# Reordering the start-up groups of the first layer across the ScalarE, VectorE and TensorE streams

A Trainium2 kernel in raw Bass, reviewed for correctness before it was run.

## The reference

~~~python
import numpy as np
import jax
import jax.numpy as jnp
def _softmax(x, axis=-1):
    return jax.nn.softmax(x, axis=axis)
def _gelu(x):
    return jax.nn.gelu(x, approximate=True)
def _silu(x):
    return jax.nn.silu(x)
def _sigmoid(x):
    return jax.nn.sigmoid(x)
def _layernorm(x, axis=-1, eps=1e-05):
    m = jnp.mean(x, axis=axis, keepdims=True)
    v = jnp.var(x, axis=axis, keepdims=True)
    return (x - m) / jnp.sqrt(v + eps)
def _scatter_add(tgt, idx, src, axis=0):
    return tgt.at[idx].add(src)
def _segment_sum(src, seg, n):
    return jax.ops.segment_sum(src, seg, n)
kernel_name = 'mk_cond_resid_d2_seqx_r4_969e3c'
def setup_inputs(seed: int=0):
    np.random.seed(seed)
    _w = jnp.asarray
    def _rec_inputs():
        import jax
        import jax.numpy as jnp
        _rk = jax.random.key(seed)
        x = -0.0005207 + 1.001 * jax.random.normal(jax.random.fold_in(_rk, 1), (2, 1024, 256), jnp.float32)
        _lenS = 1024 - jax.random.randint(jax.random.fold_in(_rk, 7), (2,), 0, max(1, 1024 // 4) + 1, jnp.int32)
        _lenS2 = 1024 - jax.random.randint(jax.random.fold_in(_rk, 8), (2,), 0, max(1, 1024 // 4) + 1, jnp.int32)
        fside_Bx8_0 = jax.random.uniform(jax.random.fold_in(_rk, 11), (2, 8), jnp.float32, 0.0, 0.556406)
        condB_sharedgateprob = jax.random.uniform(jax.random.fold_in(_rk, 12), (2,), jnp.float32, 0.0, 0.794948)
        itok_B_0_2 = jax.random.randint(jax.random.fold_in(_rk, 13), (2,), 0, 3, jnp.int32)
        return (x, fside_Bx8_0, condB_sharedgateprob, itok_B_0_2)
    x, fside_Bx8_0, condB_sharedgateprob, itok_B_0_2 = _rec_inputs()
    def _L0_cond_setup():
        import jax, jax.numpy as jnp
        import numpy as np
        E, B, S, D, F = (8, 2, 256, 256, 1024)
        key = jax.random.key(seed)
        ks = jax.random.split(key, 9)
        sc_d = 1.0 / np.sqrt(D)
        sc_f = 1.0 / np.sqrt(F)
        hidden_states = jax.random.normal(ks[0], (B, S, D), dtype=jnp.float32)
        gating_probs = jax.nn.softmax(jax.random.normal(ks[1], (B, E), dtype=jnp.float32), axis=-1)
        shared_gate_prob = jax.nn.sigmoid(jax.random.normal(ks[2], (B, 1), dtype=jnp.float32))
        Wg = jax.random.normal(ks[3], (E, D, F), dtype=jnp.float32) * sc_d
        Wu = jax.random.normal(ks[4], (E, D, F), dtype=jnp.float32) * sc_d
        Wd = jax.random.normal(ks[5], (E, F, D), dtype=jnp.float32) * sc_f
        Sg = jax.random.normal(ks[6], (D, F), dtype=jnp.float32) * sc_d
        Su = jax.random.normal(ks[7], (D, F), dtype=jnp.float32) * sc_d
        Sd = jax.random.normal(ks[8], (F, D), dtype=jnp.float32) * sc_f
        return {'hidden_states': hidden_states, 'gating_probs': gating_probs, 'shared_gate_prob': shared_gate_prob, 'Wg': Wg, 'Wu': Wu, 'Wd': Wd, 'Sg': Sg, 'Su': Su, 'Sd': Sd}
    _L0_cond_all = _L0_cond_setup()
    _L0_cond_in = {k: v for k, v in _L0_cond_all.items() if k in ('Wg', 'Wu', 'Wd', 'Sg', 'Su', 'Sd')}
    del _L0_cond_all
    def _L1_cond_setup():
        import jax, jax.numpy as jnp
        import numpy as np
        NEG_INF = -1e+30
        key = jax.random.key(seed)
        k1, k2, k3, k4, k5 = jax.random.split(key, 5)
        B, S, D, A = (16, 256, 256, 64)
        hidden = jax.random.normal(k1, (B, S, D), dtype=jnp.float32)
        W1 = jax.random.normal(k2, (D, A), dtype=jnp.float32) / np.sqrt(D)
        b1 = jax.random.normal(k3, (A,), dtype=jnp.float32) * 0.01
        v = jax.random.normal(k4, (A,), dtype=jnp.float32) / np.sqrt(A)
        prompt_type_ids = jax.random.randint(k5, (B,), 0, 3, dtype=jnp.int32)
        return {'hidden': hidden, 'W1': W1, 'b1': b1, 'v': v, 'prompt_type_ids': prompt_type_ids}
    _L1_cond_all = _L1_cond_setup()
    _L1_cond_in = {k: v for k, v in _L1_cond_all.items() if k in ('W1', 'b1', 'v')}
    del _L1_cond_all
    return {'x': x, 'fside_Bx8_0': fside_Bx8_0, 'condB_sharedgateprob': condB_sharedgateprob, 'itok_B_0_2': itok_B_0_2, 'L0_cond_Wg': _L0_cond_in['Wg'], 'L0_cond_Wu': _L0_cond_in['Wu'], 'L0_cond_Wd': _L0_cond_in['Wd'], 'L0_cond_Sg': _L0_cond_in['Sg'], 'L0_cond_Su': _L0_cond_in['Su'], 'L0_cond_Sd': _L0_cond_in['Sd'], 'L1_cond_W1': _L1_cond_in['W1'], 'L1_cond_b1': _L1_cond_in['b1'], 'L1_cond_v': _L1_cond_in['v']}
def reference(x, fside_Bx8_0, condB_sharedgateprob, itok_B_0_2, L0_cond_Wg, L0_cond_Wu, L0_cond_Wd, L0_cond_Sg, L0_cond_Su, L0_cond_Sd, L1_cond_W1, L1_cond_b1, L1_cond_v):
    import jax
    import jax.numpy as jnp
    def _L0_cond_ref(hidden_states, gating_probs, shared_gate_prob, Wg, Wu, Wd, Sg, Su, Sd):
        import jax, jax.numpy as jnp
        import numpy as np
        E, B, S, D, F = (8, 2, 256, 256, 1024)
        h = hidden_states
        g = jnp.einsum('bsd,edf->ebsf', h, Wg)
        u = jnp.einsum('bsd,edf->ebsf', h, Wu)
        expert_outs = jnp.einsum('ebsf,efd->ebsd', jax.nn.silu(g) * u, Wd)
        expert_output = jnp.einsum('be,ebsd->bsd', gating_probs, expert_outs)
        shared = jnp.einsum('bsf,fd->bsd', jax.nn.silu(h @ Sg) * (h @ Su), Sd)
        sg = shared_gate_prob[:, :, None]
        return (1.0 - sg) * expert_output + sg * shared
    def _L1_cond_ref(hidden, W1, b1, v, prompt_type_ids):
        import jax, jax.numpy as jnp
        import numpy as np
        NEG_INF = -1e+30
        B, S, D = hidden.shape
        attn_in = jnp.tanh(jnp.einsum('bsd,da->bsa', hidden, W1) + b1)
        scores = jnp.einsum('bsa,a->bs', attn_in, v)
        idx = jnp.arange(S)
        j = idx[:, None]
        l = idx[None, :]
        prefix_m = l <= j
        postfix_m = l >= j
        cloze_m = l != j
        pt = prompt_type_ids[:, None, None]
        mask = jnp.where(pt == 0, prefix_m[None], jnp.where(pt == 1, postfix_m[None], cloze_m[None]))
        masked_scores = jnp.where(mask, scores[:, None, :], NEG_INF)
        p = jax.nn.softmax(masked_scores, axis=-1)
        cnt = jnp.sum(mask, axis=-1).astype(hidden.dtype)
        pooled = jnp.einsum('bjl,bld->bjd', p, hidden) / cnt[..., None]
        return pooled
    x = x + _L0_cond_ref(x, fside_Bx8_0, condB_sharedgateprob[:, None], L0_cond_Wg, L0_cond_Wu, L0_cond_Wd, L0_cond_Sg, L0_cond_Su, L0_cond_Sd)
    x = x + _L1_cond_ref(x, L1_cond_W1, L1_cond_b1, L1_cond_v, itok_B_0_2)
    return x
_drawn_inputs = setup_inputs
def setup_inputs(seed=0):
    import zlib
    import numpy as np
    out = dict(_drawn_inputs(seed))
    spreads = {}
    factors = {'L1_cond_W1': 19.605, 'L1_cond_b1': 64.0, 'L1_cond_v': 38.561}
    for name, (base, spread) in spreads.items():
        noise = np.random.default_rng([zlib.crc32(name.encode()), seed]).standard_normal(out[name].shape)
        drawn = base * np.exp(spread * noise) if base else spread * noise
        out[name] = jnp.asarray(drawn.astype(out[name].dtype))
    for name, factor in factors.items():
        out[name] = (out[name] * factor).astype(out[name].dtype)
    return out
~~~

## The kernel before

This version passed the check below.

Parts that the change does not touch are left out, as marked.

~~~python
import itertools
from contextlib import ExitStack
from math import prod
import concourse.bass as bass
from concourse import mybir
F32 = mybir.dt.float32
F32R = mybir.dt.float32r
I32 = mybir.dt.int32
ALU = mybir.AluOpType
ACT = mybir.ActivationFunctionType
AX_X = mybir.AxisListType.X
P = 128
BANK = 512
NEG_INF = -1e30
XQ = {1: 0, 2: 1, 7: 2, 6: 3, 4: 4, 5: 5, 3: 6}
WQ = {1: 0, 2: 1, 3: 2, 5: 3, 7: 4, 6: 5, 4: 6}
NP = 7
def cond_resid_kernel(nc, x, fside, shared_gate, prompt_type, Wg, Wu, Wd, Sg, Su, Sd, W1, b1, v, out):
    B, S, D = x.shape
    E, _, F = Wg.shape
    A = W1.shape[1]
    KD = D // P
    NT = S // BANK
    NJ = S // P
    NEXP = E + 1
    FT = F // P
    PAIR = 2
    LAG = 2
    HB = LAG + 1
    WR = 3
    DR = 3
    DN = 8
    RAWS = 2
    RAWD = 3
    JB = BANK // D
    NB = NJ // JB
    PIECE = 2
    CUT = 32
    XA = D + 2
    LANES = (0, 32, 64, 96)
    LANE = 32
    uses = [(e, f) for e in range(NEXP) for f in range(FT)]
    NU = len(uses)
    groups = [(b, n, n == 0, n == NU - 1) for b in range(B) for n in range(NU)]
    NG = len(groups)
# ... lines 46 to 48 left out
    SPS = NU // PAIR - 1
    KEEP = 3
# ... lines 51 to 53 left out
    with ExitStack() as ctx:
# ... lines 55 to 62 left out
        def bank(name):
            return ctx.enter_context(nc.psum_tensor(name, [P, BANK], F32))
        def banks(name, n):
            return ctx.enter_context(nc.psum_tensor(name, [P, n, BANK], F32))
        def sem(name):
            return ctx.enter_context(nc.semaphore(name))
# ... lines 69 to 110 left out
        LIES = {"a11": [(5, 6)], "s3": [(7, 8)], "s2": [(14, 17)],
# ... lines 112 to 211 left out
        wq_kept = nc.dram_tensor("wq_kept", [NU, P, 2, NP, P], F32, kind="Internal").ap()
        wd_kept = nc.dram_tensor("wd_kept", [NU // PAIR, P, 2, DN, P], F32, kind="Internal").ap()
# ... lines 214 to 230 left out
        xT_done = sem("xT_done")
        xT_copied = sem("xT_copied")
        xT_own = sem("xT_own")
        s_done = [sem(f"s_done{b}") for b in range(B)]
        w0_stored = sem("w0_stored")
        xs_hi_done = [sem(f"xs_hi_done{b}") for b in range(B)]
        xs_split = [sem(f"xs_split{b}") for b in range(B)]
        staged_g = [sem(f"staged_g{s}") for s in range(RAWS)]
        staged_u = [sem(f"staged_u{s}") for s in range(RAWS)]
# ... lines 240 to 322 left out
        HEAD = 2
        BLOCKS = ("blkmax", "diag", "before", "after")
        JOINS = ("max1", "max2")
        CARRIED = ("carg", "cmax")
        EDIAG = ("ediag",)
        MAXIMA = ("neg", "negr", "negl", "neg0", "neg1")
        dve_steps(0, *BLOCKS, *CARRIED, "earg", "bias", *JOINS, *MAXIMA[:4], "parg0", "neg1", "parg1", *EDIAG)
        PARTS = {0: (range(0, 1), range(1, 2), range(2, 4), range(4, 6), range(6, 8)),
                 1: [range(j, j + HEAD) for j in range(0, NJ, HEAD)]}
        SCALED = (1, 1)
        BY_ACT = [SCALED[0] * NJ + j for j in PARTS[SCALED[0]][SCALED[1]]]
# ... lines 334 to 344 left out
        ADD_AT = end_of_b[0] + LAG + 1
# ... lines 346 to 352 left out
        COL = e_ps[:, 0:NJ]
        ROW = [ps[:, 0:P] for ps in (g_ps, acc[0][NT - 1])]
        BLK = [ps[:, 0:NJ] for ps in (e_ps, v_ps[0])]
        MAXB = [[e_ps, e_ps], [acc[d][NT - 1] for d in range(KD)]]
        SUM = [ps[:, 0:XA] for ps in (v_ps[1], g_ps)]
        POOLED_PAIR = [acc_of[0], v_both]
        POOLED = [acc[0][0], acc[1][0], *v_ps]
# ... lines 360 to 364 left out
        ABOUT = {"a11": 0, "a12": 2, "s4": 3, "s1": 4, "s3": 5, "s2": 6, "a22": 7}
# ... lines 366 to 368 left out
        P_BANK = {"a11": acc[0][0][:], "s3": acc[1][0][:], "s2": acc[0][1][:]}
        TURN = acc[1][1][:]
        LAST = [[g_ps[:], v_ps[0]], [acc[0][1], e_ps[:]]]
        ATT = [[e_ps[:]], [acc[1][1][:, 0:BANK // 2], acc[1][0][:, 0:BANK // 2]]]
        TURNS = ("a22", "a12", "s1", "s4")
# ... lines 374 to 378 left out
        FIRST_TURN, LAST_TURN = NU + 2, NG - 1
# ... lines 380 to 384 left out
        CONST_STEPS = 6 + 6 + 12 + 4 + 6 + 6 + 2 + B * (6 + 6 + 3)
        SQ = {5: 0, 7: 1, 6: 2, 3: 3}
        X1_AT = 20
        BLOCK = {1: (0, 0), 2: (0, 1), 4: (1, 1)}
        ROUNDED = ((1, 2, 0, 4, 5, 7, 6, 3), (1, 2, 7, 6, 4, 5, 3))
        COPIED = (1, 2, 4)
# ... lines 391 to 416 left out
        MOVES = list(itertools.product(range(KD), range(P // CUT), range(P // CUT)))
# ... lines 418 to 512 left out
        def _(pool):
# ... lines 514 to 747 left out
            for b in range(B):
# ... lines 749 to 751 left out
                if b == 0:
                    for p in range(SPS):
# ... lines 754 to 781 left out
                        elif p in X1_SPLIT:
                            if p == X1_SPLIT[0]:
                                pool.wait_ge(x1_moved[0], len(MOVES) * 16)
                                pool.wait_ge(x1_ones, 1)
                                pool.wait_ge(dve_l1, DVE_L1["neg1", 0])
                            k = X1_SPLIT.index(p)
                            split_x1(NB // 2 + k // 2, k % 2)
                    assert steps[0] == CONST_STEPS
                    join()
            pool.wait_ge(p_done[3], NG)
            pool.wait_ge(x1_ones, B)
            pool.wait_ge(diag_zeroed, B)
# ... lines 794 to 815 left out
        def _(act):
# ... lines 817 to 821 left out
            def copy_xT(b, *blocks):
                for t, k in blocks:
                    act.wait_ge(xT_done, (b * NT + t) * KD + k + 1)
                    nc.scalar.activation(xT[:, b, k, t * BANK:(t + 1) * BANK], acc[k][t][:],
                                         ACT.Copy).then_inc(xT_copied, 1)
            def round_x(b, q):
                if (b, q) == (1, ROUNDED[1][0]):
                    act.wait_ge(w0_stored, 16)
                if q in SQ:
# ... lines 831 to 835 left out
                nc.scalar.activation(xs_hi[b][:, XQ[q], :], x_source(b, q), ACT.Copy).then_inc(xs_hi_done[b], 1)
            def round_w(n):
                act.wait_ge(t_step, sums_made(n))
                if n == 2:
# ... lines 840 to 854 left out
            def round_td(k):
                act.wait_ge(td_step, 3 * (k + 1))
                nc.scalar.activation(wd[:, k % DR, 0, 4:DN, :], raw_d[k % RAWD][:, 4:DN, :],
                                     ACT.Copy).then_inc(td_hi_done, 1)
            def seed(i):
                act.wait_ge(p_done[1], i + 1)
                if i >= NU + 2:
# ... lines 862 to 867 left out
            def gate_first(i):
# ... lines 869 to 871 left out
                nc.scalar.activation(silu0[:, i % 2, :], g_ps[:], ACT.Silu).then_inc(silu0_done, 1)
            def keep_p7(i):
                act.wait_ge(p_done[7], i + 1)
                if i > 1:
                    act.wait_ge(up1_done, i - 1)
                nc.scalar.activation(p7_sb[:], e_ps[:], ACT.Copy).then_inc(p7_copied, 1)
            def keep_v(i):
                act.wait_ge(p_done[6], i + 1)
                if i > 1:
                    act.wait_ge(gate1_done, i - 1)
                nc.scalar.activation(v_part[:], v_ps[i % 2][:], ACT.Copy).then_inc(v_copied, 1)
            def gate_second(i):
                if i == 0:
                    act.wait_ge(p_done[4], 1)
# ... lines 886 to 888 left out
                nc.scalar.activation(silu1[:], gate1[:] if i else e_ps[:], ACT.Silu).then_inc(silu1_done, 1)
            def round_h(t, i):
                act.wait_ge(h_done[t], i + 1)
                if i >= HB:
# ... lines 893 to 958 left out
                    src = carry[b][:, j * P:(j + 1) * P]
                    if b == 0:
                        act.wait_ge(max_copied, n + 1)
                    else:
                        act.wait_ge(max_done, b * NT + n + 1)
                        src = MAXB[b][n][:, at]
                    nc.scalar.activation(carry[b][:, j * P:(j + 1) * P], src, ACT.Exp,
                                         bias=carry_bias[:, b, j:j + 1]).then_inc(carry_exp, 1)
            def round_carry(b, n):
                half = slice(n * BANK, (n + 1) * BANK)
                act.wait_ge(carry_exp, b * NJ + (n + 1) * BANK // P)
                act.wait_ge(max_done, (b + 1) * NT)
                nc.scalar.activation(carry_r[b][:, half], carry[b][:, half], ACT.Copy,
                                     scale=carry_sign[:, 0:1]).then_inc(carry_rounded, 1)
            def exp_probs(b, blocks):
                act.wait_ge(col_ready, b + 1)
                for j in blocks:
                    n, at = j * P // BANK, slice(j * P % BANK, j * P % BANK + P)
                    src = probT[b][:, j, :]
                    if b == 0:
                        act.wait_ge(dve_l1, DVE_L1[f"parg{n}", b])
                    else:
                        act.wait_ge(mask_added, n + 1)
                        src = MAXB[b][n][:, at]
                    nc.scalar.activation(probT[b][:, j, :], src, ACT.Exp,
                                         bias=score_col[:, b, j:j + 1]).then_inc(prob_done, 1)
            def first_bank(k):
                if k == 0:
                    tanh(0, 0)
                elif k == 1:
                    copy_col(0)
                elif k in (6, 7):
                    copy_max(k - 6)
            def second_bank(k):
                if k == 1:
                    copy_row(0)
            round_x(0, 1)
            round_x(0, 2)
            act.wait_ge(xT_done, KD + 1)
            nc.scalar.activation(X21[0], acc[0][1][:], ACT.Copy).then_inc(xs_hi_done[0], 1)
            act.wait_ge(xs_split[0], 1)
            copy_xT(0, BLOCK[1])
            round_x(0, 4)
            act.wait_ge(staged_g[0], 16)
            nc.scalar.activation(weights(1)[0][:, 0:2, :], raw[:, 0, 1:3, P:PAIR * P], ACT.Copy).then_inc(gu1_hi_done, 1)
            act.wait_ge(xs_split[0], 2)
            copy_xT(0, BLOCK[2])
            gate_first(0)
            round_x(0, 5)
            act.wait_ge(xs_split[0], ROUNDED[0].index(4) + 1)
            copy_xT(0, BLOCK[4])
            round_x(0, 7)
            round_w(1)
            seed(1)
            round_x(0, 6)
            gate_second(0)
            round_w(2)
            keep_p7(1)
            gate_first(1)
            round_h(0, 0)
            keep_v(1)
            round_x(0, 3)
            seed(2)
            round_w(3)
            gate_second(1)
            keep_p7(2)
            gate_first(2)
            round_h(1, 0)
            keep_v(2)
            round_h(0, 1)
            seed(3)
            round_h(1, 1)
            ROUND_X1 = {X1_AT + 8 + 2 * k: (q,) for k, q in enumerate(ROUNDED[1])}
            for i in range(PAIR, NU):
                if i > PAIR:
                    seed(i + 1)
                gate_second(i)
                if i == PAIR:
                    round_w(4)
                gate_first(i + 1)
                round_h(1, i)
                keep_p7(i + 1)
                round_h(0, i)
                keep_v(i + 1)
                if i in round_at:
                    round_w(round_at[i])
                for q in ROUND_X1.get(i, ()):
                    round_x(1, q)
                if i == PAIR:
                    round_td(0)
                if i % PAIR:
                    round_td(i // PAIR)
                else:
                    round_d(i // PAIR)
            def even(i, p):
                if p:
                    round_c("s1", p - 1)
                    round_c("s2", p - 1)
                seed(i + 1)
                gate_second(i)
                first_bank(L1_STEP.get(i))
                if p:
                    round_c("s4", p - 1)
                gate_first(i + 1)
                if p == SPS:
                    round_c("s3", p)
                keep_p7(i + 1)
                round_c("a11", p)
                keep_v(i + 1)
                second_bank(L1_STEP.get(i))
            def odd(i, p):
                if p < SPS:
                    round_c("s3", p)
                if i + 1 < NG:
                    seed(i + 1)
                if p == SPS:
                    act.wait_ge(c_used["a11"], SPS)
                    nc.scalar.activation(res[:], P_BANK["a11"], ACT.Copy).then_inc(p1_kept, 1)
                gate_second(i)
                if i + 1 < NG:
                    gate_first(i + 1)
                round_c("a22", p)
                if i + 1 < NG:
                    keep_p7(i + 1)
                round_c("a12", p)
                if i + 1 < NG:
                    keep_v(i + 1)
            for p in range(SPS + 1):
                even(NU + p * PAIR, p)
                odd(NU + p * PAIR + 1, p)
            halves = [range(n * BANK // P, (n + 1) * BANK // P) for n in range(NT)]
            exp_blocks(0)
            for n in range(NT):
                exp_carry(0, halves[n])
                round_carry(0, n)
                exp_probs(0, halves[n])
            act.wait_ge(c_used["s4"], SPS)
            act.wait_ge(prob_done, NJ)
            copy_sum(0)
            tanh(1, 0)
# ... lines 1099 to 1113 left out
            act.wait_ge(dve_l1, DVE_L1[f"rden{blocks.start}", b])
            act.wait_ge(pool_done, b * NJ + blocks.stop)
            for i in blocks:
                nc.scalar.activation(x2[:, b, i, :], POOLED[i % len(POOLED)][:, 0:D], ACT.Copy,
                                     scale=rden[:, b, i:i + 1]).then_inc(scaled, 1)
        @block.vector
        def _(dve):
            nc.vector.memset(blank[:].bitcast(F32), 0.0).then_inc(blank_ready, 1)
            def half_of(b, t, k):
                return xT[:, b, k, t * BANK:(t + 1) * BANK]
            def combine_x(b, q):
                a11, a12, a21, a22 = (half_of(b, t, k) for t in range(NT) for k in range(KD))
                if b:
                    dve.wait_ge(xs_split[0], len(ROUNDED[0]))
                    dve.wait_ge(x_turned, KD * NT)
                dst = sum_of(b, q)
                if q == 5:
                    ins = nc.vector.scalar_tensor_tensor(out=dst, in0=a22 if b else acc[1][1][:], scalar=-1.0, in1=a21,
                                                         op0=ALU.mult, op1=ALU.subtract)
                elif q == 7:
                    ins = nc.vector.tensor_tensor(dst, a11, a21 if b else acc[0][1][:], ALU.subtract)
                elif q == 6:
                    dve.wait_ge(s_done[b], SQ[5] + 1)
                    ins = nc.vector.scalar_tensor_tensor(out=dst, in0=sum_of(b, 5), scalar=-1.0, in1=a11,
                                                         op0=ALU.mult, op1=ALU.subtract)
                else:
                    dve.wait_ge(s_done[b], SQ[6] + 1)
                    ins = nc.vector.tensor_tensor(dst, a12, sum_of(b, 6), ALU.subtract)
                ins.then_inc(s_done[b], 1)
            def turn_x(k, t):
                half = slice(t * BANK, (t + 1) * BANK)
                dve.wait_ge(x_cut_loaded[k], P // CUT * 16)
                nc.vector.transpose(xT[:, 1, k, half], x_cut[:, k, half]).then_inc(x_turned, 1)
            def rest_x(b, q):
                dve.wait_ge(xs_hi_done[b], ROUNDED[b].index(q) + 1)
                nc.vector.tensor_tensor(xs_lo[b][:, XQ[q], :], x_source(b, q),
                                        xs_hi[b][:, XQ[q], :].bitcast(F32), ALU.subtract).then_inc(xs_split[b], 1)
            def rest_w(n):
                dve.wait_ge(gu_hi_done, n)
                hi, lo = weights(n)
                s, j = n // PAIR % RAWS, n % PAIR
                part = slice(2 if n == 1 else 0, NP)
                nc.vector.tensor_tensor(lo[:, part, :], raw[:, s, 1 + part.start:8, j * P:(j + 1) * P],
                                        hi[:, part, :].bitcast(F32), ALU.subtract).then_inc(gu_split, 1)
            rest_x(0, 1)
            rest_x(0, 2)
            dve.wait_ge(xs_hi_done[0], ROUNDED[0].index(0) + 1)
            nc.vector.tensor_copy(half_of(0, 1, 0), acc[0][1][:]).then_inc(xT_own, 1)
            nc.vector.tensor_tensor(X21[1], acc[0][1][:], X21[0].bitcast(F32), ALU.subtract).then_inc(xs_split[0], 1)
            dve.wait_ge(xs_hi_done[0], ROUNDED[0].index(4) + 1)
            dve.wait_ge(xT_own, 1)
            combine_x(0, 5)
            rest_x(0, 4)
            dve.wait_ge(gu1_hi_done, 1)
            nc.vector.tensor_tensor(weights(1)[1][:, 0:2, :], raw[:, 0, 1:3, P:PAIR * P],
                                    weights(1)[0][:, 0:2, :].bitcast(F32), ALU.subtract).then_inc(gu1_split, 1)
            dve.wait_ge(xT_copied, COPIED.index(1) + 1)
            dve.wait_ge(xs_split[0], ROUNDED[0].index(0) + 1)
            combine_x(0, 7)
            rest_x(0, 5)
            combine_x(0, 6)
            rest_x(0, 7)
            rest_w(1)
            rest_x(0, 6)
            COMBINE_X1 = {X1_AT + 2 * k: (q,) for k, q in enumerate(SQ)}
            TURN_X1 = {X1_AT - 8 + 2 * k * NT + 2 * t: (k, t) for k in range(KD) for t in range(NT)}
            REST_X1 = {X1_AT + 9 + 2 * k: (q,) for k, q in enumerate(ROUNDED[1])}
            def gate_of(i):
                b, n = groups[i][:2]
                e = uses[n][0]
                return gates[:, b, e:e + 1]
            def second_gate(i):
                dve.wait_ge(p_done[4], i + 1)
                dve.wait_ge(v_copied, i)
                if i:
                    dve.wait_ge(silu1_done, i)
                nc.vector.tensor_tensor(gate1[:], e_ps[:], v_part[:], ALU.add).then_inc(gate1_done, 1)
            def second_up(i):
                dve.wait_ge(p_done[5], i + 1)
                dve.wait_ge(p7_copied, i)
                if 1 <= i <= PAIR:
                    dve.wait_ge(h_done[1], i)
                nc.vector.tensor_tensor(up1[:], v_ps[i % 2][:], p7_sb[:], ALU.add).then_inc(up1_done, 1)
            def hidden_second(i):
                dve.wait_ge(silu1_done, i + 1)
                if i:
                    dve.wait_ge(up1_done, i)
                else:
                    dve.wait_ge(p_done[3], 1)
                if i >= NU:
                    r, p = i - NU, (i - NU) // PAIR
                    if i == NU:
                        dve.wait_ge(gu_split, NU - 1)
                        dve.wait_ge(gu0_split, 3)
                        dve.wait_ge(d_split, NU)
                        dve.wait_ge(td_split, NU // PAIR)
                    if r % PAIR == 0:
                        dst = a21[p % 2]
                        if p >= 2:
                            dve.wait_ge(c_split["s1"], p - 1)
                    else:
                        dst = a_own
                        dve.wait_ge(c_split["a11"], p + 1)
                        if p < SPS:
                            dve.wait_ge(sum_made["s3"], p + 1)
                else:
                    dst = h1
                    if i:
                        dve.wait_ge(h_split[1], i)
                    else:
                        dve.wait_ge(gate_step, 3)
                nc.vector.scalar_tensor_tensor(out=dst[:], in0=silu1[:], scalar=gate_of(i), in1=up1[:] if i else UP0_BANK[:],
# ... lines 1226 to 1252 left out
            def empty(i):
# ... lines 1254 to 1260 left out
                nc.vector.tensor_tensor(dst, TURN, dst, ALU.add).then_inc(emptied, 1)
            def rest_h(t, i):
                dve.wait_ge(h_hi_done[t], i + 1)
                nc.vector.tensor_tensor(h_lo[t][:, i % HB, :], h_of(t, i), h_hi[t][:, i % HB, :].bitcast(F32),
# ... lines 1265 to 1357 left out
                    e_diag[b][:, :, 0:3 * NJ:NJ], e_blk[:, b, :].unsqueeze(2).broadcast_to([P, NJ, 3]),
                    zero[:, 0:1].unsqueeze(2).broadcast_to([P, NJ, 3]), ALU.add))
            def turn_x1(b, k, t):
                tok = slice(t * BANK, (t + 1) * BANK)
                dve.wait_ge(acc_read[t], KD * (b + 1))
                nc.vector.transpose(x1_cut[b][:, k, :, t * NJ // NT:(t + 1) * NJ // NT, :].rearrange("p c j d -> p j c d"),
                                    xT[:, b, k, tok].rearrange("p (j c d) -> p j c d", c=P // CUT, d=CUT)
                                    ).then_inc(x1_turned[b], 1)
            def rest_sum(b):
                dve.wait_ge(sum_rounded, b + 1)
                nc.vector.scalar_tensor_tensor(out=blk_sum[:, b, :], in0=SUM[b], scalar=low_sum[:, 0:1],
                                               in1=blk_sum[:, b, :].bitcast(F32), op0=ALU.mult,
                                               op1=ALU.add).then_inc(sum_copied, 1)
            def finish(b, *parts):
                for k in parts:
                    blocks = PARTS[b][k]
                    j, n = blocks.start, b * NJ + blocks.start
                    some, at = slice(j, blocks.stop), slice(j % HEAD, j % HEAD + len(blocks))
                    pair = POOLED_PAIR[n // HEAD % len(POOLED_PAIR)]
                    dve.wait_ge(pool_done, b * NJ + blocks.stop)
                    step_done(f"den{j}", b, nc.vector.tensor_tensor(den[:, b, some], pair[:, at, D], cnt[:, b, some],
                                                                    ALU.mult))
                    after_step(f"den{j}", b)
                    step_done(f"rden{j}", b, nc.vector.reciprocal(rden[:, b, some], den[:, b, some]))
                    if (b, k) == SCALED:
                        continue
                    after_step(f"rden{j}", b)
                    for i in blocks:
                        nc.vector.scalar_tensor_tensor(out=x2[:, b, i, :], in0=pair[:, i % HEAD, 0:D],
                                                       scalar=rden[:, b, i:i + 1], in1=x1[b][:, i, 0:D],
                                                       op0=ALU.mult, op1=ALU.add).then_inc(out_done, 1)
            def second_layer(k):
                if k == 1:
                    dve.wait_ge(const_step, CONST_STEPS)
                    block_maxima(0)
                elif k == 2:
                    maxima_beside(0)
                elif k == 3:
                    carry_biases(0)
                    max_joins(0)
                elif k == 4:
                    negative_maxima(0)
                    negative_parts(0)
                elif k in (5, 6):
                    spread_out(0, k - 5)
            def second_layer_bank(k):
                if k == 3:
                    carried_maxima(0)
                    block_args(0)
                elif k in (6, 7):
                    prob_args(0, k - 6)
            hidden_first(0)
            rest_w(2)
            dve.wait_ge(xT_copied, COPIED.index(2) + 1)
            combine_x(0, 3)
            rest_h(0, 0)
            second_gate(1)
            hidden_second(0)
            second_up(1)
            rest_x(0, 3)
            rest_w(3)
            hidden_first(1)
            rest_h(1, 0)
            rest_h(0, 1)
            hidden_second(1)
            second_up(2)
            second_gate(2)
            for i in range(PAIR, NU):
                if i == PAIR:
                    rest_h(1, 1)
                else:
                    second_gate(i)
                    second_up(i)
                hidden_second(i)
                if i - 1 in round_at:
                    rest_w(round_at[i - 1])
                hidden_first(i)
                rest_h(1, i)
                rest_h(0, i)
                if i in TURN_X1:
                    turn_x(*TURN_X1[i])
                for q in COMBINE_X1.get(i, ()):
                    combine_x(1, q)
                for q in REST_X1.get(i, ()):
                    rest_x(1, q)
            def even(i, p):
                second_gate(i)
                if i == ADD_AT:
                    add_acc(1)
                empty(i - 1)
                second_up(i)
                hidden_second(i)
                second_layer_bank(L1_STEP.get(i))
                if p == 0:
                    c12, c22 = into("s4", 1), into("s1", 1)
                    nc.vector.tensor_tensor(c12, c12, c22, ALU.subtract).then_inc(x_less, 1)
                else:
                    rest_c("s1", p - 1)
                    rest_c("s2", p - 1)
                hidden_first(i)
                if p:
                    rest_c("s4", p - 1)
                if p == SPS:
                    rest_c("s3", p)
                rest_c("a11", p)
                second_layer(L1_STEP.get(i))
            def odd(i, p):
                second_gate(i)
                empty(i - 1)
                second_up(i)
                hidden_second(i)
                if p == 0:
                    add_acc(0)
                rest_c("s3", p)
# ... lines 1472 to 1476 left out
            def last_odd(i, p):
                second_gate(i)
                second_up(i)
                hidden_second(i)
                empty(i - 1)
                dve.wait_ge(p1_kept, 1)
# ... lines 1483 to 1498 left out
            for p in range(SPS):
                even(NU + p * PAIR, p)
                odd(NU + p * PAIR + 1, p)
            even(NG - PAIR, SPS)
            last_odd(NG - 1, SPS)
            last_adds()
            rest_sum(0)
# ... lines 1506 to 1520 left out
        def _(pe):
# ... lines 1522 to 1537 left out
            def product(q, i, ps, start):
                b = groups[i][0]
                if i == first_of_b[b]:
                    pe.wait_ge(xs_split[b], XQ[q] + 1)
                elif i == 1:
                    pe.wait_ge(xs_split[0], ROUNDED[0].index(q) + 1)
                hi, lo = weights(i)
                three_pass(ps[:], hi[:, WQ[q], :], lo[:, WQ[q], :], xs_hi[b][:, XQ[q], :], xs_lo[b][:, XQ[q], :],
                           start, True).then_inc(p_done[q], 1)
            def first_group(first_half):
# ... lines 1548 to 1555 left out
                for ps, w, t, signals in steps:
                    for k in range(KD):
                        if ps is g_ps:
                            pe.wait_ge(gu0_split, 1)
                            pe.wait_ge(xs_split[0], k + 1)
                        elif ps is v_ps[0]:
                            pe.wait_ge(gu0_split, 2)
                        elif ps is e_ps and k == 0:
                            pe.wait_ge(xs_split[0], ROUNDED[0].index(0) + 1)
                        elif ps is e_ps:
                            pe.wait_ge(xs_split[0], ROUNDED[0].index(4) + 1)
                        else:
                            pe.wait_ge(xT_copied, COPIED.index(4) + 1)
                        n = t * KD + k
                        mm = three_pass(ps[:], *w[k], whole[n], rest[n], k == 0, k == KD - 1)
                        if signals[k]:
                            mm.then_inc(p_done[signals[k]], 1)
            def gate_start(i):
# ... lines 1574 to 1582 left out
                product(1, i, g_ps, True)
            def gate_end(i):
                pe.wait_ge(seeded, i)
                product(2, i, g_ps, False)
            def p7(i):
                if i == 1:
                    pe.wait_ge(gu_split, i)
# ... lines 1590 to 1594 left out
                product(7, i, e_ps, True)
            def p6(i):
                product(6, i, v_ps[i % 2], False)
            def p4(i):
                pe.wait_ge(p7_copied, i)
                product(4, i, e_ps, False)
            def p5(i):
                pe.wait_ge(v_copied, i)
                product(5, i, v_ps[i % 2], False)
            def p3(i):
                pe.wait_ge(up1_done, i)
                product(3, i, v_ps[i % 2], False)
            def down(t, i):
                b, n, first, end = groups[i]
                pe.wait_ge(d_split, n + 1)
                if first and b == 0:
                    pe.wait_ge(xs_split[0], len(ROUNDED[0]))
                    pe.wait_ge(xT_own, 1)
                    pe.wait_ge(xT_copied, len(BLOCK))
                pe.wait_ge(h_split[t], i + 1)
                for d in range(KD):
# ... lines 1616 to 1636 left out
            def last_down(f, t):
                k, q = SP0 + SPS, (("a11", "s3"), ("a12", "a22"))[f][t]
                if f == 0 and t == 0:
                    pe.wait_ge(wd_fetched[k % DR], (SPS // DR + 1) * 16)
                    pe.wait_ge(silu0_done, NG)
                    pe.wait_ge(h_done[0], NG - 1)
                elif f == 0:
                    pe.wait_ge(res_step, 1)
                    pe.wait_ge(gate1_done, NG - 1)
                if f == 0:
                    down_sum(("a12", "a22")[t], SPS - 1, LAST[t][0], True, False)
# ... lines 1648 to 1730 left out
            def bank_free(n):
# ... lines 1732 to 1737 left out
                elif n >= len(POOLED):
                    if n - len(POOLED) in BY_ACT:
                        pe.wait_ge(scaled, BY_ACT.index(n - len(POOLED)) + 1)
                    else:
                        pe.wait_ge(out_done, out_steps(n - len(POOLED) + 1))
# ... lines 1743 to 1771 left out
                                          blk_sum[:, b, :], start=first, stop=not first, skip_group_check=True)
                    if not first:
                        mm.then_inc(pool_done, 1)
            bank_users = {0: ((tanh_done, 1), None),
                          1: ((col_ready, 1), (row_copied, 2)),
                          3: ((dve_l1, DVE_L1["earg", 0]), None),
                          6: ((dve_l1, DVE_L1["parg0", 0]), None),
                          7: ((dve_l1, DVE_L1["parg1", 0]), None)}
            bank_users = {i: bank_users[k] for i, k in L1_STEP.items() if k in bank_users}
            def first_bank(k):
                if k not in (None, 2, 4, 5):
                    pe.wait_ge(gate1_done, L1_AT + L1_EVERY * k)
                if k == 0:
                    attn(0, 0)
                elif k == 1:
                    score_cols(0, 0)
                elif k == 3:
                    spread_blocks(0)
                elif k in (6, 7):
                    spread_maxima(0, k - 6)
            def second_bank(k):
                if k == 1:
                    pe.wait_ge(silu0_done, L1_AT + L1_EVERY * k + 2)
                    score_rows(0)
            pe.wait_ge(blank_ready, 1)
            keep_busy(7, *v_ps)
            pe.wait_ge(ident_ready, 1)
            transpose_x(0)
            keep_busy(2, *v_ps)
            transpose_x(1)
            first_group(True)
            gate_start(1)
            first_group(False)
            gate_end(1)
            p7(1)
            p6(1)
            for i in range(1, NG):
                if i == L1_AT:
                    pe.wait_ge(const_step, CONST_STEPS)
                p4(i)
                if i + 1 < NG:
                    gate_start(i + 1)
                p5(i)
                first_bank(L1_STEP.get(i))
                if i >= NU + LAG:
                    p = (i - NU) // PAIR - 1
                    if i % PAIR == 0:
                        own_sum("a11", p)
                        own_sum("s3", p)
                    else:
                        own_sum("s2", p)
                elif i >= LAG:
                    down(0, i - LAG)
                if i + 1 < NG:
                    gate_end(i + 1)
                if i > 1:
                    p3(i)
                if i + 1 < NG:
                    p7(i + 1)
                    p6(i + 1)
                if i == 1:
                    p3(i)
                second_bank(L1_STEP.get(i))
                if i == NG - 1:
                    last_down(0, 0)
                if i >= NU + LAG:
                    turn_sum(i)
                elif i >= LAG:
                    down(1, i - LAG)
            last_down(0, 1)
            last_down(1, 0)
            last_down(1, 1)
            block_sums(0)
            attn(1, 0)
            attn(1, 1)
            score_cols(1, 0)
            score_cols(1, 1)
            pool_probs(0, range(1))
            pool_carries(0, range(1))
            score_rows(1)
            pool_probs(0, range(1, 2))
            pool_carries(0, range(1, 2))
            transpose_x1(1, 0)
            spread_blocks(1)
            transpose_x1(1, 1, 2, 3)
            pick_maxima()
            pool_probs(0, range(2, 4))
            pool_carries(0, range(2, 4))
            block_sums(1)
            add_mask(0)
            for j in range(4, NJ, HEAD):
                pool_probs(0, range(j, j + HEAD))
                pool_carries(0, range(j, j + HEAD))
            add_mask(1)
            for j in range(0, NJ, 2 * HEAD):
                pool_carries(1, range(j, j + HEAD), first=True)
                pool_probs(1, range(j, j + HEAD), first=False)
                pool_probs(1, range(j + HEAD, j + 2 * HEAD))
                pool_carries(1, range(j + HEAD, j + 2 * HEAD))
_INS = ["x", "fside_Bx8_0", "condB_sharedgateprob", "itok_B_0_2", "L0_cond_Wg", "L0_cond_Wu", "L0_cond_Wd",
        "L0_cond_Sg", "L0_cond_Su", "L0_cond_Sd", "L1_cond_W1", "L1_cond_b1", "L1_cond_v"]
def kernel(**inputs):
    import numpy as np
    import concourse.bacc as bacc
    from concourse.bass_utils import run_bass_kernel_spmd
    nc = bacc.Bacc("TRN2", target_bir_lowering=False, num_devices=1)
    arrays, args = {}, []
    for name in _INS:
        a = np.ascontiguousarray(inputs[name])
        arrays[f"in_{name}"] = a
        args.append(nc.dram_tensor(f"in_{name}", a.shape, mybir.dt.from_np(a.dtype), kind="ExternalInput").ap())
    args.append(nc.dram_tensor("out_x", inputs["x"].shape, F32, kind="ExternalOutput").ap())
    cond_resid_kernel(nc, *args)
    return run_bass_kernel_spmd(nc, [arrays], core_ids=[0]).results[0]["out_x"]
~~~

## The change

The change shortens the pipeline's fill by moving work that the next product needs ahead of work that can wait. ScalarE runs some of the second-half Silus and some of the seeds earlier for the first groups. VectorE takes the remainder of group 0's hidden tile and the second-half gate and up sums of group 1 before `hidden_second(0)`. TensorE starts `p7` of group 2 before `gate_end` in trip 1. The steady-state loop keeps its order from the fifth group on, and no arithmetic is changed.

~~~diff
--- before.py
+++ after.py
@@ -1008,41 +1008,50 @@
             act.wait_ge(xs_split[0], ROUNDED[0].index(4) + 1)
             copy_xT(0, BLOCK[4])
             round_x(0, 7)
             round_w(1)
+            gate_second(0)
             seed(1)
             round_x(0, 6)
-            gate_second(0)
             round_w(2)
             keep_p7(1)
             gate_first(1)
             round_h(0, 0)
             keep_v(1)
+            seed(2)
             round_x(0, 3)
-            seed(2)
             round_w(3)
-            gate_second(1)
             keep_p7(2)
             gate_first(2)
             round_h(1, 0)
             keep_v(2)
             round_h(0, 1)
+            gate_second(1)
             seed(3)
             round_h(1, 1)
+            gate_second(2)
+            round_w(4)
             ROUND_X1 = {X1_AT + 8 + 2 * k: (q,) for k, q in enumerate(ROUNDED[1])}
             for i in range(PAIR, NU):
-                if i > PAIR:
+                if i > 2 * PAIR:
                     seed(i + 1)
-                gate_second(i)
-                if i == PAIR:
-                    round_w(4)
+                    gate_second(i)
                 gate_first(i + 1)
-                round_h(1, i)
-                keep_p7(i + 1)
-                round_h(0, i)
-                keep_v(i + 1)
+                if i < 2 * PAIR:
+                    keep_p7(i + 1)
+                    round_h(1, i)
+                    keep_v(i + 1)
+                    round_h(0, i)
+                else:
+                    round_h(1, i)
+                    keep_p7(i + 1)
+                    round_h(0, i)
+                    keep_v(i + 1)
                 if i in round_at:
                     round_w(round_at[i])
+                if i < 2 * PAIR:
+                    seed(i + 2)
+                    gate_second(i + 1)
                 for q in ROUND_X1.get(i, ()):
                     round_x(1, q)
                 if i == PAIR:
                     round_td(0)
@@ -1163,14 +1172,14 @@
             dve.wait_ge(xs_hi_done[0], ROUNDED[0].index(4) + 1)
             dve.wait_ge(xT_own, 1)
             combine_x(0, 5)
             rest_x(0, 4)
+            dve.wait_ge(xT_copied, COPIED.index(1) + 1)
+            dve.wait_ge(xs_split[0], ROUNDED[0].index(0) + 1)
+            combine_x(0, 7)
             dve.wait_ge(gu1_hi_done, 1)
             nc.vector.tensor_tensor(weights(1)[1][:, 0:2, :], raw[:, 0, 1:3, P:PAIR * P],
                                     weights(1)[0][:, 0:2, :].bitcast(F32), ALU.subtract).then_inc(gu1_split, 1)
-            dve.wait_ge(xT_copied, COPIED.index(1) + 1)
-            dve.wait_ge(xs_split[0], ROUNDED[0].index(0) + 1)
-            combine_x(0, 7)
             rest_x(0, 5)
             combine_x(0, 6)
             rest_x(0, 7)
             rest_w(1)
@@ -1407,15 +1416,15 @@
                 elif k in (6, 7):
                     prob_args(0, k - 6)
             hidden_first(0)
             rest_w(2)
+            rest_h(0, 0)
+            second_gate(1)
             dve.wait_ge(xT_copied, COPIED.index(2) + 1)
             combine_x(0, 3)
-            rest_h(0, 0)
-            second_gate(1)
-            hidden_second(0)
             second_up(1)
             rest_x(0, 3)
+            hidden_second(0)
             rest_w(3)
             hidden_first(1)
             rest_h(1, 0)
             rest_h(0, 1)
@@ -1821,16 +1830,19 @@
                     else:
                         own_sum("s2", p)
                 elif i >= LAG:
                     down(0, i - LAG)
-                if i + 1 < NG:
+                if i == 1:
+                    p7(i + 1)
                     gate_end(i + 1)
-                if i > 1:
+                    p6(i + 1)
                     p3(i)
-                if i + 1 < NG:
+                elif i + 1 < NG:
+                    gate_end(i + 1)
+                    p3(i)
                     p7(i + 1)
                     p6(i + 1)
-                if i == 1:
+                else:
                     p3(i)
                 second_bank(L1_STEP.get(i))
                 if i == NG - 1:
                     last_down(0, 0)
~~~

## The check

The check is the build for the chip, then a run in the instruction-level simulator with its race detector on. The run must end, and the outputs must be finite and agree with the reference within bounds. The ways it can end:

A. it passes
B. a data race: two accesses to the same memory (SBUF, PSUM or DRAM) that nothing orders, a PSUM bank conflict among them
C. a semaphore race: a wait that different increments can meet, or an increment or clear that is not ordered with a wait and can change what the wait sees
D. deadlock or hang: instructions wait on each other for ever, whether the build finds the cycle, the simulator stops, or the run times out
E. NaN or inf turns up in an output or on the way
F. wrong values: finite, but they differ from the reference by more than the check allows
G. a read of memory that was never written or still holds another tile's data, or an access out of bounds
H. the build refuses the kernel: no space, an operand or instruction that the hardware rules do not allow, or a check of the builder such as low-precision accumulation
I. the chip stops the program with an error

## The review, before the run

The change only moves instructions within in-order engine streams. The main risk is therefore a wait placed ahead of the increment that satisfies it.

**ScalarE counts.**
- The prologue runs `seed(1)`, `seed(2)`, `seed(3)` and `gate_second(0)`, `(1)`, `(2)`.
- Trip i=2 runs `seed(4)` and `gate_second(3)`. Trip i=3 runs `seed(5)` and `gate_second(4)`. Trip i=4 runs neither. Trip i=5 resumes with `seed(6)` and `gate_second(5)` under `if i > 2 * PAIR`. Each index occurs once and in order.
- `round_w(4)` still occurs once.
- `round_x(0, q)` still follows `ROUNDED[0]` = 1, 2, 0, 4, 5, 7, 6, 3, so waits of the form `ROUNDED[0].index(q) + 1` keep their meaning.

**Early VectorE moves.**
- `combine_x(0, 7)` moves ahead of the `gu1_split` subtraction and takes its two waits with it. The order 5, 7, 6, 3 on `s_done[0]` still matches `SQ`.
- `rest_h(0, 0)` waits for `round_h(0, 0)`. That follows `gate_first(1)` on ScalarE and needs only `hidden_first(0)`, which is already done.
- `second_gate(1)` needs `p_done[4]` ≥ 2, `v_copied` ≥ 1 and `silu1_done` ≥ 1. `p4(1)`, `keep_v(1)` and `gate_second(0)` supply these without anything later on VectorE.

**TensorE trip 1.** The order is now `p7(2)`, `gate_end(2)`, `p6(2)`, `p3(1)`. `p6(2)` uses `v_ps[0]` and `p3(1)` uses `v_ps[1]`, so the two accumulations are in different banks. `seed(2)` now precedes `round_x(0, 3)`, and `gate_end(2)` needs only that seed.

**Least trusted place: `second_up(1)` against `hidden_second(0)` on VectorE.** The new order is `second_gate(1)`, `combine_x(0, 3)`, `second_up(1)`, `rest_x(0, 3)`, `hidden_second(0)`. The unchanged `second_up` contains:

`if 1 <= i <= PAIR: dve.wait_ge(h_done[1], i)`

With i=1 and PAIR=2 the condition holds, so VectorE waits for `h_done[1]` ≥ 1.

The increment on `hidden_second` lies in omitted lines, but its meaning is fixed by `round_h`, which waits `act.wait_ge(h_done[t], i + 1)`. `h_done[1]` therefore reaches 1 when `hidden_second(0)` finishes. `hidden_first(0)` feeds `h_done[0]`. An extra increment of `h_done[1]` from elsewhere would let `round_h(1, 0)` read `h1` before it is written, which the passing version rules out.

`hidden_second(0)` now sits behind this wait in the same in-order stream. In the earlier version it came just before `second_up(1)`, so the wait was met.

The stall spreads to the other engines:
- `up1_done` stays at 0, so TensorE stops in `p3(1)` at `pe.wait_ge(up1_done, i)`.
- ScalarE reaches `keep_p7(2)` and stops at `act.wait_ge(up1_done, i - 1)`, which needs 1.
- Neither engine can raise `h_done[1]`.

For i=1 the wait protects no `up1` data: `hidden_second(0)` reads `UP0_BANK` and not `up1`. For i=2 it guards the single `up1` buffer, and `hidden_second(1)` still precedes `second_up(2)`. Narrowing the condition to `i == PAIR`, or restoring the order, would remove this cycle.

**Races before that point.** `combine_x(0, 7)` reads `acc[0][1]` and the first xT block behind the `xs_split` and `xT_copied` waits. The early `gate_second(0)` reads `e_ps` after `p_done[4]`, while `seed(1)` still waits on `p_done[1]`. No unordered pair appears in the visible code before the stall.

**Numerics, shapes and memory.** Operands, dtypes, tiles and banks are unchanged, so the build has no new reason to refuse the kernel and values have no new reason to drift.

Chances: A 2%, B 2%, C 1%, D 93%, E 0.5%, F 0.5%, G 0.5%, H 0.3%, I 0.2%.

Forecast: D

## The result

The version deadlocked.

~~~text
DeadlockException: Deadlock detected!
simulate(): machine quiescent with 8 timeline(s) still parked — deadlock:
  core 0 I-2373: parked on SemWait { wait: SyncWait { sync_type: semaphore, id: 170, ant_name: Some("up1_done"), wait_mode: sem_ge_imm, wait_value: Some(1), wait_reg: None }, receive_overhead_ns: 8 }
  core 0 I-2375: parked on DeviceAcquire { device: Engine { engine: Activation, component: WAIT_STAGE }, role: OTHER, parts: DeviceParts { mask: 65535, mode: 0 } }
  core 0 I-237: parked on SemWait { wait: SyncWait { sync_type: semaphore, id: 152, ant_name: Some("gu_split"), wait_mode: sem_ge_imm, wait_value: Some(3), wait_reg: None }, receive_overhead_ns: 0 }
  core 0 I-6342: parked on SemWait { wait: SyncWait { sync_type: semaphore, id: 173, ant_name: Some("h_done1"), wait_mode: sem_ge_imm, wait_value: Some(1), wait_reg: None }, receive_overhead_ns: 7 }
  core 0 I-6344: parked on DeviceAcquire { device: Engine { engine: DVE, component: WAIT_STAGE }, role: OTHER, parts: DeviceParts { mask: 65535, mode: 0 } }
  core 0 I-6347: parked on DeviceAcquire { device: Engine { engine: DVE, component: WAIT_STAGE }, role: OTHER, parts: DeviceParts { mask: 65535, mode: 0 } }
  core 0 I-988: parked on SemWait { wait: SyncWait { sync_type: semaphore, id: 126, ant_name: Some("staged_g1"), wait_mode: sem_ge_imm, wait_value: Some(32), wait_reg: None }, receive_overhead_ns: 8 }
  core 0 I-9890: parked on SemWait { wait: SyncWait { sync_type: semaphore, id: 170, ant_name: Some("up1_done"), wait_mode: sem_ge_imm, wait_value: Some(1), wait_reg: None }, receive_overhead_ns: 12 }
  Core 0: DVE waits for an instruction of its own.
  Core 0: DVE is stuck at I-6342 (TensorTensor, kernel.py:1205): h_done1 (Sem173) is 0 and must be >= 1. DVE I-6348 (TensorScalarPtr, kernel.py:1234) would add 1, but comes 3 instructions after this wait, on the same engine; 143 more instructions would add to it.
  Core 0: ACT is stuck at I-2373 (Activation, kernel.py:877): up1_done (Sem170) is 0 and must be >= 1. DVE I-6342 (TensorTensor, kernel.py:1205) would add 1, but DVE is stuck at it; 142 more instructions would add to it.
  Core 0: PE is stuck at I-9890 (EventSemaphore, just before kernel.py:1544): up1_done (Sem170) is 0 and must be >= 1. DVE I-6342 (TensorTensor, kernel.py:1205) would add 1, but DVE is stuck at it; 142 more instructions would add to it.
  Core 0: SP is stuck at I-237 (DMACopy, kernel.py:411): gu_split (Sem152) is 2 and must be >= 3. DVE I-6350 (TensorTensor, kernel.py:1165) would add 1, but comes 4 instructions after I-6342, where DVE is stuck; 68 more instructions would add to it.
[cut]
~~~

## The repair

A later version passed the same check. Against the failing version:

~~~diff
--- before.py
+++ after.py
@@ -1194,19 +1194,19 @@
             def second_gate(i):
                 dve.wait_ge(p_done[4], i + 1)
                 dve.wait_ge(v_copied, i)
                 if i:
                     dve.wait_ge(silu1_done, i)
                 nc.vector.tensor_tensor(gate1[:], e_ps[:], v_part[:], ALU.add).then_inc(gate1_done, 1)
             def second_up(i):
                 dve.wait_ge(p_done[5], i + 1)
                 dve.wait_ge(p7_copied, i)
-                if 1 <= i <= PAIR:
+                if i == PAIR:
                     dve.wait_ge(h_done[1], i)
                 nc.vector.tensor_tensor(up1[:], v_ps[i % 2][:], p7_sb[:], ALU.add).then_inc(up1_done, 1)
             def hidden_second(i):
                 dve.wait_ge(silu1_done, i + 1)
                 if i:
                     dve.wait_ge(up1_done, i)
                 else:
                     dve.wait_ge(p_done[3], 1)
                 if i >= NU:
~~~

## Why

**The lines.** The fault lies between a moved call and a guard the change left alone. In the failing version VectorE's start-up stream reads:

`second_gate(1)`, the `xT_copied` wait, `combine_x(0, 3)`, `second_up(1)`, `rest_x(0, 3)`, `hidden_second(0)`.

Before the change, `hidden_second(0)` stood directly in front of `second_up(1)`. The unchanged body of `second_up` still held:

`if 1 <= i <= PAIR:` / `dve.wait_ge(h_done[1], i)`

With `PAIR = 2`, trip i=1 takes the branch and waits for `h_done[1]` to reach 1.

**Waiter and holder.** In VectorE's code order the waiter, `second_up(1)`, comes first. The holder, `hidden_second(0)`, comes later in the same in-order stream. The waiter waits for an increment that only a later instruction of its own engine can make.

**Matching the message.** With E=8, `NEXP` is 9; `FT` is 1024/128 = 8; `NU` is 72; `NG` is 2 × 72 = 144.
- `second_up` is called for i = 1 to 143, which is 143 increments of `up1_done`. The tool counts I-6342 plus "142 more", with `up1_done` still 0, so I-6342 is `second_up(1)`.
- `hidden_second` is called for i = 0 to 143, which is 144 increments. The tool counts I-6348 plus "143 more", with `h_done1` at 0, so I-6348 is `hidden_second(0)`. It "comes 3 instructions after this wait, on the same engine".

**What follows from it.**
- TensorE needs `up1_done` ≥ 1. Its only printed wait of that kind is the one in `p3(i)`, `pe.wait_ge(up1_done, i)`, which gives i=1.
- ScalarE is held at I-2373 with the same value. `keep_p7` waits for `up1_done` ≥ i − 1, which gives `keep_p7(2)`.
- SP needs `gu_split` ≥ 3. The next increment, I-6350, also lies behind I-6342 on VectorE. In the code, `rest_w(3)` follows `hidden_second(0)`.

None of these engines can raise `h_done1`, so the machine stays still.

**The repair.** One line changes: `if 1 <= i <= PAIR:` becomes `if i == PAIR:`. At i=1 the wait on `h_done[1]` is gone, so `second_up(1)` needs only `p_done[5]` ≥ 2 and `p7_copied` ≥ 1. Neither comes from a later VectorE instruction. `hidden_second(0)` then runs in its new place.

This cures the cycle and does not merely silence the check. `second_up(1)` writes only `up1`, and `hidden_second(0)` takes `UP0_BANK[:]` instead, through `in1=up1[:] if i else UP0_BANK[:]`. At i=2 the wait stays, because `hidden_second(1)` reads `up1` before `second_up(2)` overwrites it. `hidden_second(1)` still precedes `second_up(2)` in the stream. The repaired version passed the check, with the race detector on.

**Not involved.** The ScalarE reordering, the TensorE order in trip 1 and the move of `combine_x(0, 7)` stay as they were in the passing repair. Putting `hidden_second(0)` back in front of `second_up(1)` should also break the cycle; that is not run.

**Not settled.** The list is cut, and the engine that waits on `staged_g1` is not named in what remains. It is most likely another consequence. Whether the reordering saves time is not shown.

## On a chip

A chip would hang too: the wait on `h_done[1]` can be met only by a later instruction of the same in-order VectorE stream, so no timing can release it. The Trainium skill's page "Debugging Trainium Hangs" names an unsatisfiable set of semaphore waits as a cause of kernel hangs and gives an execution timeout as the way such a run ends. This rests on that page and the code, since no chip run is shown.

## The review in hindsight

The review was right in letter and cause. The deciding step was to open the unchanged body of `second_up` and put numbers in: "With i=1 and PAIR=2 the condition holds, so VectorE waits for `h_done[1]` ≥ 1." It then placed `hidden_second(0)` behind that wait in the same stream.

The increment itself is not printed. The review inferred it from the consumer, `act.wait_ge(h_done[t], i + 1)` in `round_h`. The tool message confirms that: I-6348 would add the 1.

It also predicted the stops in `p3(1)` and `keep_p7(2)`, and both agree with the message. It named `i == PAIR` as a way out and said why trip 1 needs no guard, which is the repair that passed. It did not mention SP, which is held through `gu_split` because `rest_w(3)` lies behind the stuck instruction. That is a consequence and does not change the verdict.

## What to carry to other kernels

When calls are reordered within one engine's stream, expand each moved call, and each call it passes, and list the waits inside with the trip's real numbers. A wait on a semaphore that no other engine raises can be met only if the instructions that raise it to the awaited value stand earlier in that stream. If such a wait blocks the new order, ask which bytes it protects in that trip: here it protected no `up1` data in trip 1, and the repair that dropped it there passed, while in trip 2 it still guards `up1`.
